# A change to a kernel

A Trainium2 kernel in Tile. Each change is traced through the code before it is run; then its result is given, and at the end why.

## The kernel

This version passes the check below. Parts that the changes do not touch are left out, as marked.

~~~python
import math
from contextlib import ExitStack
import concourse.bass as bass
import concourse.tile as tile
from concourse import mybir
from concourse._compat import with_exitstack
from concourse.masks import make_identity
F32 = mybir.dt.float32
BF = mybir.dt.bfloat16
I32 = mybir.dt.int32
F16 = mybir.dt.float16
U8 = mybir.dt.uint8
AF = mybir.ActivationFunctionType
ALU = mybir.AluOpType
AX = mybir.AxisListType
ET = mybir.EngineType
PSUM = bass.MemoryType.PSUM
P = 128
EPS = 1e-5
ALPHA, MU = 0.01, 2.5
ZS = MU * (1.0 - ALPHA) * math.sqrt(2.0)
GC = (1.0 - ALPHA) / ZS
LIN = ALPHA / GC
# ... lines 24 to 35 stand in the diff
SIGMA = 4.95
ROW = P + 1
BIG = 2047.0
ZP = 128
ROUND = 12582912.0
NOBIN_ROW = float(1 << 17)
@with_exitstack
def gnn_kernel(
    ctx: ExitStack,
    tc: tile.TileContext,
    x: bass.AP,
    src_row: bass.AP,
    src_col: bass.AP,
# ... lines 49 to 61 left out
):
    nc = tc.nc
    N, D = x.shape
    R, E = f_t.shape
    NT = E // P
    assert D == P and E % P == 0
    NB = (N + P - 1) // P
# ... lines 69 to 73 left out
    sups = chunks(NT, SUP)
    NS = len(sups)
    PER = SUP // GRP
    NG = (NT + GRP - 1) // GRP
    eps_of, left = [], NS
    for n in PARTS:
        n = min(n, left)
        if n:
            eps_of.append((NS - left, n))
            left -= n
    if left:
        eps_of[-1] = (eps_of[-1][0], eps_of[-1][1] + left)
    EPOCHS = len(eps_of)
    CAP, ZMIN = [], []
    for a, n in eps_of:
        last_groups = UNPAIRED / (SUP // GRP)
# ... lines 90 to 96 stand in the diff
        ZMIN.append(max(0, math.floor((n * SUP * P * P / N - dev) / ZP) * ZP) if len(ZMIN) < BUFS else 0)
    assert all(c <= CAP[k % BUFS] for k, c in enumerate(CAP)) and (EPOCHS - 1) // BUFS < GRP
    Q = [c // P for c in CAP]
    ROWS = 2 * max(Q)
    SPAN = [ROWS // q for q in Q]
    assert all(NB * c + P + max(CAP) + 2 * int(BIG) < NOBIN_ROW and c < BIG - 1 for c in CAP)
    const = ctx.enter_context(tc.tile_pool(name="const", bufs=1))
    dram = ctx.enter_context(tc.tile_pool(name="dram", bufs=1, space=bass.MemoryType.DRAM))
    HEAD = 4
    h_dram = dram.tile([N + P, 3 * D], BF, name="h_dram")
    h_head = dram.tile([HEAD * P, 3 * D], BF, name="h_head")
    rel_dram = dram.tile([1, E], U8, name="rel_dram")
    SPILL = P + int(BIG) + max(CAP)
    SPILLS = 2
    stores = [dram.tile([NB * CAP[k] + SPILLS * SPILL, ROW], F32, name=f"buf{k}") for k in range(min(BUFS, EPOCHS))]
    bufs = [stores[k % BUFS][0:NB * CAP[k], :] for k in range(EPOCHS)]
    wide = [stores[k % BUFS][0:NB * CAP[k] + SPILLS * SPILL, :] for k in range(EPOCHS)]
    tab = dram.tile([N + P, D], F32, name="tab")
    NEWS = 20
    BATCH = 6
    STACK = 6 * R
    w_parts = dram.tile([2 * (STACK + 3), P], BF, name="w_parts")
    f_parts = dram.tile([STACK * (NS - NEWS), SUP * P], BF, name="f_parts")
    ident = const.tile([P, P], F32, name="ident")
    eps = const.tile([P, 1], F32, name="eps")
    nc.vector.memset(eps, EPS)
    pcol = const.tile([P, 1], F32, name="pcol")
    nc.gpsimd.iota(pcol, pattern=[[0, 1]], base=0, channel_multiplier=1,
                   allow_small_or_imprecise_dtypes=True)
    prow = const.tile([P, 1], F32, name="prow")
# ... lines 127 to 141 left out
    ones_h = const.tile([P, P], F16, name="ones_h")
    rest_h = const.tile([P, P], F16, name="rest_h")
    assert NB % 2 == 0
    twos_h = const.tile([P, P], F16, name="twos_h")
    def early_constants():
        nc.vector.memset(onesb, 1.0)
        nc.vector.memset(ones_h, 1.0)
        nc.vector.tensor_copy(rest_h[:, :NB], irow[:, :NB])
        nc.vector.tensor_scalar(lift, ident, BIG, None, op0=ALU.mult)
        nc.vector.scalar_tensor_tensor(tri, irow, pcol, lift, op0=ALU.is_gt, op1=ALU.add)
# ... lines 152 to 158 left out
    EARLY = eps_of[-SENT_LAST][0]
    kept_tile = EARLY * SUP
    ix_kept = const.tile([P, NT - kept_tile], I32, name="ix_kept")
    kept_rows = dram.tile([P, NT - kept_tile, ROW], F32, name="kept_rows")
    assert NB <= 256
# ... lines 164 to 178 left out
    w1s = const.tile([P, P], BF, name="w1s")
    wls = const.tile([P, P], BF, name="wls")
# ... lines 181 to 183 left out
    drow = const.tile([P, SPILLS * EPOCHS], F32, name="drow")
    CB = 2
    zero = const.tile([ZP, CB * max(c - z for c, z in zip(CAP[:BUFS], ZMIN)) * ROW // ZP], F32, name="zero")
    cleans = [(b, n) for b, n in chunks(NB - 1, CB)] + [(NB - 1, 1)]
    def clear(k, c, engine):
        b, n = cleans[c]
        if b == NB - 1:
            m = CAP[k] * ROW // ZP
            rows = bufs[k][b * CAP[k]:(b + 1) * CAP[k], :].rearrange("(p s) r -> p (s r)", p=ZP)
# ... lines 193 to 195 left out
        m = (CAP[k] - ZMIN[k]) * ROW // ZP
        rows = bufs[k][b * CAP[k]:(b + n) * CAP[k], :].rearrange("(b c) r -> b c r", c=CAP[k])[:, ZMIN[k]:, :]
# ... lines 198 to 201 left out
    mv = const.tile([P, NB, 2], F32, name="mv")
    rstd = const.tile([P, NB], F32, name="rstd")
    down = const.tile([P, NB], F32, name="down")
    def stats(pool, b):
        st = pool.tile([P, 6], F32, name="st")
        nc.vector.bn_stats(st, x_sb[:, b, :])
        nc.vector.bn_aggr(mv[:, b, :], st)
    def deviations(a, b):
        nc.scalar.activation(rstd[:, a:b], mv[:, a:b, 1], AF.Sqrt, bias=eps)
        scaled_means(a, b)
    def scaled_means(a, b):
        nc.vector.reciprocal(rstd[:, a:b], rstd[:, a:b])
        nc.vector.scalar_tensor_tensor(down[:, a:b], mv[:, a:b, 0], -1.0, rstd[:, a:b], op0=ALU.mult, op1=ALU.mult)
    def rows_of_h(b, n, xn, xt, left, hs, psum):
        def scaled(a, m):
            for j in range(a, min(n, a + m)):
                nc.vector.tensor_scalar(xn[:, j], x_sb[:, b + j, :], rstd[:, b + j:b + j + 1], down[:, b + j:b + j + 1],
                                        op0=ALU.mult, op1=ALU.add)
# ... lines 220 to 223 left out
        def turned():
            pt = kept[0] = psum("pt")
            for j in range(n):
                nc.tensor.transpose(pt[:, j, :], xn[:, j], ident)
# ... lines 228 to 255 left out
    whole = (NB - 1) // GRP * GRP
# ... lines 257 to 271 left out
    def half(unit, po, ge):
        w = width(unit)
        nc.tensor.matmul(po[:, :w], w_o1, agg[:, unit[0] * P:unit[0] * P + w], start=True, stop=True)
        nc.scalar.activation(ge[:, :w], po[:, :w], AF.Gelu, scale=ZS / LIN, bias=bz)
    def bent(unit, po, ge, sm):
        w = width(unit)
        nc.vector.tensor_add(sm[:, :w], po[:, :w], ge[:, :w])
# ... lines 279 to 289 left out
    with tc.tile_pool(name="ld", bufs=4) as ld, \
            tc.tile_pool(name="edge", bufs=2) as edge, \
            tc.tile_pool(name="cnt", bufs=3) as cnt, \
            tc.tile_pool(name="msg", bufs=9) as msg, \
            tc.tile_pool(name="row", bufs=4) as rowp, \
            tc.tile_pool(name="ps1", bufs=1, space=PSUM) as ps1, \
            tc.manual_schedule(engines={ET.PE, ET.DVE, ET.Activation, ET.SP}):
        marks = ps1.tile([P, GRP * P], F32, name="irow_ps")
# ... lines 298 to 301 left out
        fbufs = [ld.tile([P, SUP * P], F32, name=f"f{i}", bufs=1) for i in range(NF)]
        def fill(i, engine):
            engine.memset(fbufs[i], 1.0)
        FEW = 10 * SUP
        def parts_tile():
            return edge.tile([P, GRP, 3, D], BF, name="hs")
        early = (eps_of[0][1] + 3) * PER
        banks = ["pg0", "pg1"]
        pu_names = ["pu"]
        def bank(name):
            banks.append(banks.pop(0))
            return ps1.tile([P, GRP, P], F32, name=banks[-1])
# ... lines 314 to 316 left out
        def rounded(to, sf, between):
            nc.vector.tensor_scalar(between, sf, 1.0 / P, -(P - 1) / (2.0 * P), op0=ALU.mult, op1=ALU.add)
            nc.vector.tensor_scalar(between, between, ROUND, None, op0=ALU.add)
            nc.vector.tensor_scalar(to, between, -ROUND, None, op0=ALU.add)
        def head_of(c, bank=bank):
            a, n = c * CH, min(CH, NT - c * CH)
            s0, m = a // GRP, (n + GRP - 1) // GRP
            rw = rowp.tile([P, ROWS, ROW], F32, name="rw").rearrange("p q r -> p (q r)")
# ... lines 325 to 365 left out
            def limits():
                nc.vector.tensor_reduce(lh[:, 0, c:c + 1], rel, op=ALU.min, axis=AX.X)
                nc.vector.tensor_reduce(lh[:, 1, c:c + 1], rel, op=ALU.max, axis=AX.X)
            def bounded():
                most = edge.tile([1, 1], F32, name="most")
                nc.vector.tensor_reduce(most, base_f[:, :early], op=ALU.max, axis=AX.X)
# ... lines 372 to 375 left out
            def placed():
                nc.vector.scalar_tensor_tensor(lo_b[:, a + z:a + n], hi_b[:, a + z:a + n], -float(P), sf[:, z:],
                                               op0=ALU.mult, op1=ALU.add)
# ... lines 379 to 384 left out
        met = const.tile([P, 2 * MOST_PAIRS], F16, name="met")
        h_first = met.bitcast(BF)[:, :3 * D].rearrange("p (b k d) -> p b k d", b=1, k=3)
# ... lines 387 to 394 left out
        nc.sync.dma_start(fbufs[0][0:R, :], f_t[:, 0:SUP * P])
# ... lines 396 to 406 left out
        nc.gpsimd.dma_start(h_dram[NB * P:N + P, :], zero[:N + P - NB * P, 0:3 * D // 2].bitcast(BF))
# ... lines 408 to 427 left out
        flow, rest_of = [], list(range(EARLY, NS))
        start, gap = eps_of[1][0], (eps_of[5][0] - eps_of[1][0]) // (NS - EARLY)
        for s in range(EARLY):
            flow.append(s)
            if s >= start and (s - start) % gap == gap - 1 and rest_of:
                flow.append(rest_of.pop(0))
# ... lines 434 to 440 left out
        epoch = [k for k, (a, n) in enumerate(eps_of) for _ in range(n)]
        first = {a * PER: k for k, (a, n) in enumerate(eps_of)}
        loaded, onehot, bins_of, slots, hidden, taken = {}, {}, {}, {}, {}, {}
        paired, host, wanting, since_pair = {}, {}, [], 0
        ends_of = [(a + n) * PER - 1 for a, n in eps_of]
        for p, g in enumerate(seq):
            if g // PER >= EARLY:
                continue
            since_pair += 1
            if wanting and p >= wanting[0][0] + 5:
                host[g] = wanting.pop(0)[1]
                assert epoch[g // PER] == epoch[host[g] // PER]
            elif (since_pair >= (math.floor, math.ceil)[len(paired) % 2](EVERY[epoch[g // PER]])
                  and (epoch[g // PER] or p >= FIRST_PAIRED) and seq[p - 1] // PER < EARLY and g + UNPAIRED < ends_of[epoch[g // PER]]):
                paired[g] = len(paired)
                wanting.append((p, g))
# ... lines 457 to 466 stand in the diff
                return
            t0, nt = sups[s]
            e0, n = t0 * P, nt * P
            if place_of[s] >= NEWS:
                i = place_of[s] - NEWS
                whole = fbufs[(NEWS + i // 2) % NF].bitcast(BF)
                if i % 2 == 0 and i < 2 * NF:
                    nc.vector.memset(whole[96:P, :], 1.0)
                fb = whole[:, i % 2 * SUP * P:(i % 2 + 1) * SUP * P]
                r0 = (s - NEWS) * STACK
                nc.sync.dma_start(fb[0:STACK, :n], f_parts[r0:r0 + STACK, :n])
                loaded[s] = (fb,)
                targets(s)
# ... lines 480 to 486 left out
        def targets(s):
            t0, nt = sups[s]
            e0, n = t0 * P, nt * P
            rb = ld.tile([P, SUP * P], U8, name="rbc", bufs=3)
            nc.sync.dma_start(rb[:, :n], rel_dram[:, e0:e0 + n].to_broadcast([P, n]))
            loaded[s] += (rb,)
            if s < FEW // SUP:
# ... lines 494 to 496 left out
        def window(s):
            hw = ld.tile([P, PER, D], BF, name="hw")
# ... lines 499 to 505 left out
        def pick_part(g):
# ... lines 507 to 509 left out
            if i == 0:
                onehot[s] = edge.tile([P, SUP * P], BF, name="oh", bufs=3)
            o, n = i * GRP * P, groups[g][1] * P
            oh = onehot[s][:, o:o + n]
            if i == 1 and epoch[s] == 0 and s >= NEWS + 2:
                nc.vector.tensor_scalar(oh, loaded[s][1][:, o:o + n], prow, None, op0=ALU.is_equal)
                return
            nc.scalar.activation(oh, loaded[s][1][:, o:o + n], AF.Abs, bias=pneg if s < FEW // SUP else nrow)
            nc.scalar.activation(oh, oh, AF.Relu, scale=-1.0, bias=onesb[:, 0:1])
# ... lines 519 to 521 left out
        def tiles_of(k):
            g = eps_of[k][0] * PER
            return sum(groups[i][1] for i in range(g, min(g + eps_of[k][1] * PER, NG)))
        rings = [cnt.tile([P, n, NB], F16, name=f"so{i}", bufs=1) for i, n in enumerate((16, 9))]
        free = [0, 0]
        marked, doubled = {}, {}
        def ones_tile():
            return cnt.tile([P, 2 * GRP * P], F16, name="eo", bufs=2)
        def double(s, engine):
# ... lines 531 to 533 left out
            to = doubled[s] = cnt.tile([P, SUP, 2], F16, name="ed")
# ... lines 535 to 539 left out
        def mark_bins(s):
            t, n = sups[s]
            eo = ones_tile()[:, :SUP * NB].rearrange("p (j b) -> p j b", b=NB)
            es = cnt.tile([P, SUP // 2, NB], F16, name="es", bufs=1)
# ... lines 544 to 548 left out
            nc.vector.tensor_tensor(es[:, :m], eo[:, 0:2 * m:2], eo[:, 1:2 * m:2], op=ALU.add)
            marked[s] = (eo, es)
        def starts_tile():
            assert max(n for _, n in eps_of) * SUP <= GRP * P
            return cnt.tile([P, GRP * P], F32, name="hic", bufs=2)
        def places_of_counts(g, n):
            kept = s_of(g) >= EARLY
# ... lines 556 to 558 left out
        def bins(g):
# ... lines 560 to 565 left out
            if g in first:
                k = first[g]
                m = FEW if g == 0 else tiles_of(k)
                if s_of(g) < EARLY:
                    begins[k] = (t, starts_tile())
                else:
                    begins[k] = (t, cnt.tile([P, eps_of[k][1] * SUP], F32, name=f"hic{k}", bufs=1))
                nc.vector.tensor_scalar(begins[k][1][:, :m], hi_b[:, t:t + m], float(CAP[k]), -BIG, op0=ALU.mult, op1=ALU.add)
            k = epoch[s]
            assert n in (1, GRP) and (n == GRP or not (g in pair_no or g in host))
            own = marked[s][0][:, i * GRP:i * GRP + n]
            two = marked[s][1][:, i * GRP // 2:(i * GRP + n) // 2]
            ring, a, then = places_of_counts(g, 1 if g in pair_no or n == 1 else 3 if g in host else 2)
# ... lines 579 to 581 left out
            if g in pair_no:
                nc.vector.scalar_tensor_tensor(then, two[:, 0], 2.0, before, op0=ALU.mult, op1=ALU.add)
            elif n == 1:
                nc.vector.tensor_add(then, before, own[:, 0])
            else:
# ... lines 587 to 589 left out
                if g in host:
                    lot = cnt.tile([P, NB], F16, name="el")
# ... lines 592 to 594 left out
            if g == LATE_END:
                nc.vector.tensor_copy(so_end, then)
            bins_of[g] = (own, ring[:, a:a + 3], lot, then)
        def rows_of_bins(k):
            if row_of.get("k") != k:
                row_of["k"] = k
                nc.vector.tensor_scalar(bin_row, irow_ps[:, :NB], float(CAP[k]), -BIG, op0=ALU.mult, op1=ALU.add)
        bin_row, row_of = mv.rearrange("p b s -> p (b s)")[:, :NB], {}
        counts = {}
        def counts_bank():
            bank_of = ps1.tile([P, GRP * P], F32, name="pc")
            m = (GRP + 1) * NB
            return bank_of[:, :m].rearrange("p (j b) -> p j b", b=NB), bank_of[:, m:m + GRP + 1]
        def count(g):
# ... lines 609 to 612 left out
            pc, sl = counts_bank()
            def part(to, by, of, start=False, stop=False):
                nc.tensor.matmul(to, by, of, start=start, stop=stop, skip_group_check=True)
            if g in pair_no:
                part(pc[:, :n], tri2, own, start=True)
                part(pc[:, 1:n:2], twos_h, own[:, 0:n:2])
                part(pc[:, :n], ones_h, since[:, 0].unsqueeze(1).to_broadcast([P, n, NB]), stop=True)
            elif n == 1:
                part(pc[:, :n], tri, own, start=True)
                part(pc[:, :n], ones_h, since[:, 0:1], stop=True)
            else:
                part(pc[:, :n], tri, own, start=True)
                part(pc[:, 1:n:2], ones_h, own[:, 0:n:2])
                part(pc[:, :n].rearrange("p (u v) b -> p u v b", v=2), ones_h,
                     since[:, 0:2].unsqueeze(2).to_broadcast([P, 2, 2, NB]), stop=lot is None)
                if lot is not None:
                    part(pc[:, n], tri, lot)
                    part(pc[:, n], ones_h, since[:, 2], stop=True)
            counts[g] = pc, sl
            if g + 1 == BY:
                pt = ps1.tile([P, GRP * P], F32, name="ph")[:, :NB]
                nc.tensor.matmul(pt, ones_h, after, start=True, stop=True)
                mm = cnt.tile([P, 2], F32, name="mm")
                nc.vector.tensor_reduce(mm[:, 0:1], pt[:, :NB - 1], op=ALU.max, axis=AX.X)
                nc.vector.tensor_scalar(bad[:, 3:4], mm[:, 0:1], float(ZMIN[0]), None, op0=ALU.is_gt)
            if (g + 1 in first or g + 1 == NG) and g != LATE_END:
                limits_of(epoch[g // PER], after)
        def limits_of(k, after):
                pt = ps1.tile([P, GRP, P], F32, name="ph")[:, 0, :NB]
                nc.tensor.matmul(pt, ones_h, after, start=True, stop=True)
                mm = cnt.tile([P, 2], F32, name="mm")
                nc.vector.tensor_reduce(mm[:, 0:1], pt, op=ALU.max, axis=AX.X)
                nc.vector.tensor_reduce(mm[:, 1:2], pt[:, :NB - 1], op=ALU.min, axis=AX.X)
                i = 4 + 2 * k
                nc.vector.tensor_scalar(bad[:, i:i + 1], mm[:, 0:1], float(CAP[k]), None, op0=ALU.is_gt)
                nc.vector.tensor_scalar(bad[:, i + 1:i + 2], mm[:, 1:2], float(ZMIN[k]), None, op0=ALU.is_lt)
        def read(g):
# ... lines 650 to 652 left out
            pc, sl = counts.pop(g)
            nc.vector.tensor_reduce(sl[:, :n], pc[:, :n], op=ALU.max, axis=AX.X)
            slots[g] = sl
        def number(g):
# ... lines 657 to 660 left out
            if s_of(g) < EARLY:
                ix = cnt.tile([P, GRP + 1], I32, name="ix", bufs=12)
# ... lines 663 to 665 left out
            taken[g] = ix
            if g in pair_no:
                key = cnt.tile([P, GRP], F32, name="key") if g in paired else late_keys[:, late_pairs.index(g)]
                nc.vector.scalar_tensor_tensor(key, sl[:, :n], BIG + CAP[k] - 2, hic[:, t - t0:t - t0 + n],
                                               op0=ALU.min, op1=ALU.add)
                keys_of[g] = key
                if g not in paired:
                    nc.scalar.activation(ix[:, :2], key[:, :2], AF.Copy)
                return
            nc.vector.scalar_tensor_tensor(ix[:, :n], sl[:, :n], BIG + CAP[k] - 1, hic[:, t - t0:t - t0 + n],
                                           op0=ALU.min, op1=ALU.add)
            if g in host:
                nc.vector.scalar_tensor_tensor(ix[:, GRP:], sl[:, GRP:], BIG + CAP[k] - 1, left_of[host[g]][1],
# ... lines 679 to 685 stand in the diff
        def match(g):
            kt, key = matched[g], keys_of.pop(g)
            pp = edge.tile([P, 6 * P], F32, name="mt", bufs=2)
            o = 2 * pair_no[g]
            for i in range(2):
                nc.vector.scalar_tensor_tensor(pp[:, i * 2 * P:(i + 1) * 2 * P].rearrange("p (j e) -> p j e", j=2),
                                               kt[:, :2 * P].rearrange("p (j e) -> p j e", j=2), key[:, 2 + i:3 + i],
                                               onesb.unsqueeze(1).to_broadcast([P, 2, P]),
                                               op0=ALU.is_equal, op1=ALU.mult, accum_out=met[:, o + i:o + i + 1])
            matched[g] = (kt, pp)
        def rank_left(g):
            kt, i = matched[g][0], 2 * pair_no[g]
            at_ = kt[:, 2 * P:2 * P + 2]
            nc.tensor.matmul(at_, tri, met[:, i:i + 2], start=True, stop=False, skip_group_check=True)
            nc.tensor.matmul(at_[:, 1:2], ones_h, met[:, i:i + 1], start=False, stop=True, skip_group_check=True)
        def place_left(g):
            kt, pp = matched[g]
            at_ = cnt.tile([P, 2], F32, name="at")
            nc.vector.tensor_tensor(at_, spot, kt[:, 2 * P:2 * P + 2], op=ALU.subtract)
            nc.vector.tensor_tensor(pp[:, 4 * P:].rearrange("p (j e) -> p j e", j=2),
                                    irow_ps.unsqueeze(1).to_broadcast([P, 2, P]),
                                    at_.unsqueeze(2).to_broadcast([P, 2, P]), op=ALU.is_equal)
        left_at = {}
        def number_left(g):
            (po, at_), i = left_at.pop(g), SPILLS * epoch[s_of(g)] + pair_no[g] % SPILLS
            nc.vector.tensor_scalar(at_, po, NOBIN_ROW, drow[:, i:i + 1], op0=ALU.add, op1=ALU.min)
        def permute(g):
            pp, cd = matched.pop(g)[1], apart_of.pop(g)
            po = ps1.tile([P, GRP * P], F32, name="pt")
            for j in range(3):
                w = ROW + 1 if j == 2 else ROW
                for i in range(2):
                    o = (4 + i if j == 2 else 2 * i + j) * P
# ... lines 719 to 727 stand in the diff
            nc.scalar.activation(ms[:, 1::2, :], po[:, :o].rearrange("p (j r) -> p j r", j=2)[:, :, 0:ROW], AF.Copy)
            nc.scalar.activation(lt, po[:, o:o + ROW + 1], AF.Copy)
            left_of[g] = (lt[:, :ROW], at_)
        units_of = {}
        def new(g):
            return place_of[s_of(g)] >= NEWS
        def by_edge(g):
            return new(g) and s_of(g) < EARLY
        def hide(g):
            if g >= NG:
                return
            n = groups[g][1] * P
            o = g % PER * GRP * P
            pu = ps1.tile([P, GRP * P], F32, name=pu_names[0])
            pu_names.append(pu_names.pop(0))
            nc.tensor.matmul(pu[:, :n], w1s if new(g) else w_f1, loaded[g // PER][0][:, o:o + n], start=True, stop=True)
            units_of[g] = pu
        def bend(g):
# ... lines 746 to 748 left out
            ge = edge.tile([P, GRP * P], F32, name="ge")
            nc.scalar.activation(ge[:, :n], units_of[g][:, :n], AF.Gelu, scale=ZS)
            hidden[g] = ge
        def smooth(g):
# ... lines 753 to 758 left out
            sm = edge.tile([P, GRP * P], F32, name="sm", bufs=3)
            nc.vector.scalar_tensor_tensor(sm[:, :n], units_of.pop(g)[:, :n], LIN, hidden[g][:, :n],
                                           op0=ALU.mult, op1=ALU.add)
            hidden[g] = sm
        rows_of = {}
        def gather(g):
# ... lines 765 to 768 left out
            oh, hw = onehot[g // PER], loaded[g // PER][2]
            ph = ps1.tile([P, GRP * P], F32, name="ph")
            if by_edge(g):
                for j in range(groups[g][1]):
                    a = o + j * P
                    nc.tensor.matmul(ph[:, j * P:(j + 1) * P], oh[:3 * WIN, a:a + P], hw[:3 * WIN, g % PER, :],
# ... lines 775 to 777 left out
            if g // PER < FEW // SUP:
                for q in range(3):
                    nc.tensor.matmul(ph[:, :n], hw[:, q * D:(q + 1) * D], oh[:, o:o + n], start=(q == 0), stop=(q == 2))
            else:
                nc.tensor.matmul(ph[:, :n], hw[:3 * WIN, g % PER, :], oh[:3 * WIN, o:o + n], start=True, stop=True)
            rows_of[g] = ph
        def take(g):
# ... lines 785 to 787 left out
            hg = edge.tile([P, GRP * P], F32, name="hg")
# ... lines 789 to 798 left out
        def weigh(g):
# ... lines 800 to 802 left out
            pw = ps1.tile([P, GRP * P], F32, name="pw")
            pws[g] = pw
            if not new(g):
                nc.tensor.matmul(pw[:, :n], w_f2, hidden.pop(g)[:, :n], start=True, stop=True)
                return
            ge, fb, o = hidden.pop(g), loaded[g // PER][0], g % PER * GRP * P
            if not by_edge(g):
                nc.tensor.matmul(pw[:, :n], w_f2, ge[:, :n], start=True, stop=False)
                nc.tensor.matmul(pw[:, :n], wls, fb[:, o:o + n], start=False, stop=True)
                return
            for a in range(0, n, P):
                nc.tensor.matmul(pw[:, a:a + P], ge[:, a:a + P], w_f2, start=(a == 0), stop=False, skip_group_check=True)
            for a in range(0, n, P):
                nc.tensor.matmul(pw[:, a:a + P], fb[:, o + a:o + a + P], wls, start=False, stop=(a + P == n),
                                 skip_group_check=True)
        mixed = {}
        def mix(g):
# ... lines 820 to 822 left out
            if by_edge(g):
                t, n = groups[g]
                ms = msg.tile([P, GRP, ROW], F32, name="ms")
                pw, hg = pws.pop(g), rows_of.pop(g)
                if g in paired:
                    k = epoch[s_of(g)]
                    m, t0, hic = k // BUFS, *begins[k]
                    cd = msg.tile([P, 2, ROW + 1], F32, name="cd", bufs=2)
                    pw, hg = [v.rearrange("p (j f) -> p j f", f=P) for v in (pw, hg)]
                    nc.scalar.activation(taken[g][:, :2], keys_of[g][:, :2], AF.Copy)
                    nc.vector.tensor_tensor(cd[:, :, 0:P], pw[:, 2:], hg[:, 2:], op=ALU.mult)
                    nc.vector.tensor_tensor(ms[:, 0::2, 0:P], pw[:, :2], hg[:, :2], op=ALU.mult)
                    for to, a in ((cd, t + 2), (ms[:, 0::2], t)):
# ... lines 836 to 839 left out
                    nc.scalar.activation(cd[:, :, P + 1], hic[:, t + 2 - t0:t + 4 - t0], AF.Identity, bias=shift)
                    apart_of[g] = cd
                    mixed[g] = ms
                    return
                nc.vector.tensor_tensor(ms[:, :n, 0:P], pw.rearrange("p (j f) -> p j f", f=P)[:, :n],
# ... lines 845 to 848 left out
            mt = edge.tile([P, 6 * P], F32, name="mt", bufs=2)[:, :GRP * P]
# ... lines 850 to 853 left out
            nc.vector.scalar_tensor_tensor(mt[:, :n], pws.pop(g)[:, :n], b2, rows_of.pop(g)[:, :n],
                                           op0=ALU.add, op1=ALU.mult)
            mixed[g] = mt
        def turn(g):
# ... lines 858 to 860 left out
            pt = ps1.tile([P, GRP, P], F32, name="pt")
            mt = mixed.pop(g)
            for j in range(n):
                if s_of(g) < EARLY:
                    nc.tensor.transpose(pt[:, j, :], mt[:, j * P:(j + 1) * P], ident)
                else:
                    nc.tensor.matmul(pt[:, j, :], mt[:, j * P:(j + 1) * P], w_o1, start=True, stop=True)
            mixed[g] = pt
        def send(g):
# ... lines 870 to 873 left out
            ms = msg.tile([P, GRP, ROW], F32, name="ms")
            places_in(g, ms)
            pt = mixed.pop(g)
            for j in range(n):
                nc.scalar.activation(ms[:, j, 0:P], pt[:, j], AF.Copy, scale=w_sb[:, t + j:t + j + 1])
            if s_of(g) >= EARLY:
# ... lines 880 to 889 left out
        def scatter(g, ms):
            ix = taken.pop(g)
            if g in pair_no:
# ... lines 893 to 901 left out
        def scatter_rows(g, rows, ix):
                k = epoch[g // PER]
                i = nc.gpsimd.indirect_dma_start(
                    out=(wide if g in host or g in pair_no else bufs)[k][:, :],
                    out_offset=bass.IndirectOffsetOnAxis(ap=ix, axis=0), in_=rows, in_offset=None)
# ... lines 907 to 914 left out
        for k in range(EPOCHS):
            cs = list(range(-(-NB // SPAN[k])))
            order_of.append(cs if k < EPOCHS - 1 else cs[-1:] + cs[:-1])
        def behind(k, c, n):
            i = order_of[k].index(c) + n
            return order_of[k][i] if i < len(order_of[k]) else None
        def fetch(k, c):
# ... lines 922 to 925 left out
            rw = rowp.tile([P, ROWS, ROW], F32, name="rw")
            nc.sync.dma_start(rw[:, :n * Q[k]].rearrange("p (b q) r -> p b (q r)", b=n),
                              bufs[k][b * CAP[k]:(b + n) * CAP[k], :].rearrange("(b p q) r -> p b (q r)", b=n, p=P))
# ... lines 929 to 941 left out
        def add(k, b, q):
            g = b % GRP
            c, i = b // SPAN[k], b % SPAN[k]
            if q == 0 and g == 0:
                pgs[0] = bank("pg") if pu_names == ["pu"] else ps1.tile([P, GRP, P], F32, name="pg0")
# ... lines 947 to 953 left out
            if i == SPAN[k] - 1 or b == NB - 1:
                rows_in.pop(c), sel.pop(c)
                assert len(asked) == min(AHEAD, len(order_of[k]))
                fetch(k, behind(k, c, AHEAD))
            if g == GRP - 1 or b == NB - 1:
# ... lines 959 to 964 left out
                if k == EPOCHS - SENT_LAST - 1:
                    plain.append(dst)
# ... lines 967 to 969 left out
        def fold():
            dst = plain.pop(0)
            w = dst.shape[1]
            po = ps1.tile([P, GRP * P], F32, name=("pu", "ph")[len(folded) % 2])
            nc.tensor.matmul(po[:, :w], w_o1, dst, start=True, stop=True)
            nc.scalar.activation(dst, po[:, :w], AF.Copy)
            folded.append(w)
# ... lines 977 to 982 left out
        def ask(k, n):
            for c in order_of[k][len(asked):min(AHEAD, len(asked) + n)]:
                fetch(k, c)
                asked.append(c)
        def parts(upto):
            nonlocal done
            from_here = done
            while done < upto:
# ... lines 991 to 994 left out
                add(summing, b, q)
                done += 1
        LANDED = 7
        def times(k):
            if k <= EPOCHS - SENT_LAST - 1:
                return LANDED, LANDED + 1, LANDED + 2
            return (1, 1, 2) if k == EPOCHS - SENT_LAST else (0, 0, 0)
        def spilled(k):
            if k >= EPOCHS - SENT_LAST - 1:
# ... lines 1004 to 1006 left out
        def few_places():
            nc.vector.scalar_tensor_tensor(lo_b[:, 0:FEW], hi_b[:, 0:FEW], -float(P), ssf, op0=ALU.mult, op1=ALU.add)
        def other_starts():
            m = tiles_of(0)
            nc.vector.tensor_scalar(begins[0][1][:, FEW:m], hi_b[:, FEW:m], float(CAP[0]), -BIG, op0=ALU.mult, op1=ALU.add)
# ... lines 1012 to 1021 left out
        def single_bank(name):
            return ps1.tile([P, GRP, P], F32, name=name)
        onehot[0] = edge.tile([P, SUP * P], BF, name="oh", bufs=3)
        loaded[0] = (fbufs[0], None, h_first.rearrange("p b k d -> p (b k d)"))
        pu, pw, ph, pt = [ps1.tile([P, GRP * P], F32, name=name) for name in ("pu", "pw", "ph", "pt")]
        ge, hg = [edge.tile([P, GRP * P], F32, name=name) for name in ("ge", "hg")]
        sm = edge.tile([P, GRP * P], F32, name="sm", bufs=3)
        mt = edge.tile([P, 6 * P], F32, name="mt", bufs=2)[:, :GRP * P]
        ms = msg.tile([P, GRP, ROW], F32, name="ms")
        few = edge.tile([FEW, P], U8, name="few", bufs=1)
        rw = rowp.tile([P, ROWS, ROW], F32, name="rw")
        normed, turned, shorn, product, first_part, other_parts, first_copy, first_rest, *_ = rows_of_h(
            0, 1, *[rw[:, j * GRP:(j + 1) * GRP, 0:P] for j in range(3)], h_first,
            lambda name: {"pt": pt, "ph": ph}[name].rearrange("p (j e) -> p j e", j=GRP))
# ... lines 1036 to 1041 left out
        def bend_cut(o, w):
            nc.scalar.activation(ge[:, o:o + w], pu[:, o:o + w], AF.Gelu, scale=ZS)
        def smooth_cut(o, w):
            nc.vector.scalar_tensor_tensor(sm[:, o:o + w], pu[:, o:o + w], LIN, ge[:, o:o + w], op0=ALU.mult, op1=ALU.add)
# ... lines 1046 to 1050 left out
        def weigh_cut(o, w):
            nc.tensor.matmul(pw[:, o:o + w], w_f2, sm[:, o:o + w], start=True, stop=True)
        def mix_cut(o, w):
            nc.vector.scalar_tensor_tensor(mt[:, o:o + w], pw[:, o:o + w], b2, hg[:, o:o + w], op0=ALU.add, op1=ALU.mult)
# ... lines 1055 to 1092 left out
        nc.scalar.activation(w_f2, w_f2, AF.Copy, scale=GC)
# ... lines 1094 to 1173 left out
        def rows_unit(b, n):
            rw = rowp.tile([P, ROWS, ROW], F32, name="rw")
            between = rw[:, 0:GRP, 0:P]
            parts_of = rw[:, GRP:].rearrange("p q r -> p (q r)")[:, :GRP * 3 * D // 2].bitcast(BF)
            return dict(enumerate(rows_of_h(b, n, x_sb[:, b:b + n, :], between, between,
                                            parts_of.rearrange("p (n k d) -> p n k d", k=3, d=D),
                                            lambda name: single_bank({"pt": "pg0", "ph": "pg1"}[name]))))
        PIECE = 12
        timetable = []
        def due(t, f):
            timetable.append((t, len(timetable), f))
        DUE_BY = 3 * (eps_of[0][1] * PER - 13)
# ... lines 1186 to 1188 left out
        for i, (a, n) in enumerate(chunks(NB - HEAD, PIECE)):
            due(1 + i * LOADS, lambda a=a, n=n: old_piece(HEAD + a, n))
            for b in range(n):
                due(1 + LAG + i * LOADS + b * LOADS / PIECE, lambda b=HEAD + a + b: stats(edge, b))
# ... lines 1193 to 1237 left out
        def chores(g):
            nonlocal cleared, at_first, work, done, lo, hi, summing, spill, begun
            k = epoch[g // PER]
            g0, ng = eps_of[k][0] * PER, min(eps_of[k][1] * PER, NG - eps_of[k][0] * PER)
# ... lines 1242 to 1265 left out
            if i == begins_at:
                assert done == len(work)
# ... lines 1268 to 1280 left out
        def stacked_weights():
            W = rowp.tile([P, ROWS, P], F32, name="se", bufs=2).rearrange("p q r -> p (q r)")
            w1t, lin, r = [W[:, i * P:(i + 1) * P] for i in range(3)]
            three = [W[:, (3 + 2 * i) * P:(3 + 2 * i) * P + 3 * P // 2].bitcast(BF).rearrange("p (k f) -> p k f", k=3)
# ... lines 1285 to 1289 left out
            def for_pairs():
                nc.vector.scalar_tensor_tensor(tri2, irow_ps, pcol, tri, op0=ALU.is_gt, op1=ALU.add)
                nc.vector.memset(twos_h, 2.0)
                nc.vector.tensor_sub(rest_h, ones_h, tri)
                nc.vector.memset(shift, -NOBIN_ROW)
                for i in range(2):
                    nc.vector.tensor_scalar(spot[:, i:i + 1], pcol, float(i * P), None, op0=ALU.add)
                for i in range(SPILLS * EPOCHS):
                    past = NB * CAP[i // SPILLS] + i % SPILLS * SPILL
                    nc.vector.tensor_scalar(drow[:, i:i + 1], pcol, float(past), None, op0=ALU.add)
# ... lines 1300 to 1328 left out
        HALF = SUP * P // 2
        def splitting(s0, c, h, early_one):
            m, n = R * c, sups[s0 + c - 1][1] * P
            assert c == 1 or n == SUP * P
            w = min(HALF, n - h * HALF)
            box = {}
            def asked():
                if early_one:
                    W = rowp.tile([P, ROWS, P], F32, name="se", bufs=2).rearrange("p q r -> p (q r)")
                    box["f"], flat = W[:, 0:HALF], W[:, HALF:HALF + 3 * HALF // 2].bitcast(BF)
                else:
                    box["f"] = edge.tile([P, GRP * P], F32, name="sm", bufs=3)
# ... lines 1341 to 1344 left out
                e = s0 * SUP * P
# ... lines 1346 to 1363 left out
        for a, b in ((NEWS, EARLY), (EARLY, NS - 1), (NS - 1, NS)):
            for o, c in chunks(b - a, BATCH):
                for h in range(2):
                    blocks.append((2 * (place_of[a + o] - 3) - 12, a + o, c, h))
# ... lines 1368 to 1372 left out
        assert blocks[0][0] >= 14 and blocks[1][0] >= 19, blocks[:4]
        for at_step, s0, c, h in blocks:
            for i, f in enumerate(splitting(s0, c, h, at_step < eps_of[1][0] * PER - 8)):
                todo.setdefault(at_step + (0, 5, 6, 7, 8, 9)[i], []).append(f)
        for i, f in enumerate(stacked_weights()):
            todo.setdefault(10 + i, []).append(f)
        k = 0
        SOON, SLACK, AHEAD_FROM = 10, 40, 44
        for p in range(len(seq)):
            g = seq[p]
            s = g // PER
            if p == (FEW // SUP - 3) * PER:
                assert not opening
            if p % PER == 0:
                load(sup_at(p // PER + 3))
            if s < EARLY:
# ... lines 1389 to 1394 left out
            if p >= SLACK:
                if by_edge(g) and g not in paired:
                    send(g)
                if at(p - 1) in paired:
# ... lines 1399 to 1411 left out
            if at(p + 1) in paired:
                spread_keys(at(p + 1))
            mix(at(p + 1))
            if g in paired:
                permute(g)
            if at(p + 1) in paired:
# ... lines 1418 to 1434 left out
            if g in paired:
# ... lines 1436 to 1447 left out
            if p == eps_of[1][0] * PER:
                assert not timetable
# ... lines 1450 to 1453 left out
            if p > SLACK and at(p - 1) in paired:
# ... lines 1455 to 1458 left out
            if at(p + 1) in paired:
# ... lines 1460 to 1464 left out
            assert k == 0 or not timetable
        assert not todo and by_edge(seq[-1])
        pu_names[:] = ["pu"]
        wanted = units
        def homes():
# ... lines 1470 to 1480 left out
            for name in ("hg", "sm", "hg", "sm", "sm"):
                yield edge.tile([P, GRP * P], F32, name=name, bufs=3 if name == "sm" else 2)
            yield zero[:, 0:GRP * P]
            yield edge.tile([P, 6 * P], F32, name="mt", bufs=2)[:, :GRP * P]
        places = homes()
        rows_got = []
        def old(n):
            if n < len(wanted):
                xr = next(places).rearrange("p (b d) -> p b d", b=GRP)
                old_rows(wanted[n], xr, nc.sync)
                rows_got.append((wanted[n], xr))
        def biased(n):
            if 0 <= n < len(wanted):
                with_bias(*rows_got[n], nc.vector)
        back = {}
        def refill(g):
            if g < NG:
                t, n = groups[g]
# ... lines 1499 to 1505 stand in the diff
                    mixed[g] = back[g]
# ... lines 1507 to 1518 stand in the diff
            nc.vector.tensor_reduce(ends[:, 0:1], lh[:, 0], op=ALU.min, axis=AX.X)
            nc.vector.tensor_reduce(ends[:, 1:2], lh[:, 1], op=ALU.max, axis=AX.X)
            nc.vector.tensor_scalar(bad[:, 0:1], ends[:, 0:1], 0.0, None, op0=ALU.is_lt)
            nc.vector.tensor_scalar(bad[:, 1:2], ends[:, 1:2], float(WIN - 1), None, op0=ALU.is_gt)
            bs = const.tile([P, 1], F32, name="bs")
            nc.vector.tensor_reduce(bs, bad, op=ALU.add, axis=AX.X)
            pn = ps1.tile([P, GRP * P], F32, name="pc")[:, 0:1]
            nc.tensor.matmul(pn, onesb, bs, start=True, stop=True)
            nbad = const.tile([P, 1], I32, name="nbad")
            nc.vector.tensor_copy(nbad, pn)
            return nbad
        since, of_left, ranks = [so_end], {}, {}
        def count_left(g):
            i = late_pairs.index(g)
            so = rings[1][:, i % 8]
            rows_of_bins(epoch[s_of(g)])
            nc.vector.scalar_tensor_tensor(so, bin_row, left_of[g][1], since[0], op0=ALU.is_equal, op1=ALU.add)
            pc, _ = of_left[g] = counts_bank()
            pc = pc[:, 0]
            nc.tensor.matmul(pc, tri, so, start=True, stop=False, skip_group_check=True)
            nc.tensor.matmul(pc, rest_h, since[0], start=False, stop=True, skip_group_check=True)
            since[0] = so
        def place_of_left(g):
            k = epoch[s_of(g)]
            pc, sl = of_left.pop(g)
            nc.vector.tensor_reduce(sl[:, 0:1], pc[:, 0], op=ALU.max, axis=AX.X)
            ix = ranks[g] = cnt.tile([P, GRP + 1], I32, name="ix", bufs=12)
            nc.vector.scalar_tensor_tensor(ix[:, 0:1], sl[:, 0:1], BIG + CAP[k] - 1, left_of[g][1],
                                           op0=ALU.min, op1=ALU.add)
        g1 = EARLY * PER
        assert epoch[-1] // BUFS == GRP - 1 and (epoch[s_of(g1)] - 1) // BUFS != 1
# ... lines 1550 to 1552 left out
        for g in range(g1, NG):
            k = chores(g)
            refill(g + 4)
            if g + 2 in late_pairs:
                spread_keys(g + 2)
                match(g + 2)
            if g + 1 in late_pairs:
                permute(g + 1)
                take_pairs(g + 1)
            scatter(g, back.pop(g))
            if g - 3 in late_pairs:
                scatter_rows(g - 3, left_of.pop(g - 3)[0], ranks.pop(g - 3)[:, 0:1])
            parts(lo + (hi - lo) // 2)
# ... lines 1566 to 1577 stand in the diff
            if g - g1 >= 2:
                old(g - g1 - 2)
            biased(g - g1 - 10)
        k = EPOCHS - 1
        parts(len(work))
        flag = nc.values_load(nbad[0:1, 0:1], min_val=0, max_val=P * 64)
        assert Q[k] == 1 and ROWS >= 3 * GRP
        thirds = {"rw": {}, "se": {}}
        own = marks_of(k)
        latest = {}
        def third(name, i, shape):
            if i % 3 == 0:
                latest[name] = rowp.tile(shape, F32, name=name, **({"bufs": 2} if name == "se" else {}))
            return latest[name][:, i % 3 * GRP:i % 3 * GRP + units[i][1]]
        def fetch_unit(i):
            if i < len(units):
                b, n, _ = units[i]
                rw = thirds["rw"][i] = third("rw", i, [P, ROWS, ROW])
                nc.sync.dma_start(rw, bufs[k][b * CAP[k]:(b + n) * CAP[k], :].rearrange("(b p) r -> p b r", p=P))
# ... lines 1597 to 1604 left out
        def summed_up(i):
            n, rw, se = units[i][1], thirds["rw"].pop(i), thirds["se"].pop(i)
            pg = ps1.tile([P, GRP, P], F32, name=("pg0", "pg1")[i % 2])
# ... lines 1608 to 1611 left out
        def bend_unit(i):
            w = width(units[i])
            ge = edge.tile([P, GRP * P], F32, name="ge")
            nc.scalar.activation(ge[:, :w], part_of(units[i]), AF.Gelu, scale=ZS / LIN, bias=bz)
            sm = bent_of[i] = edge.tile([P, SUP * P], BF, name="oh", bufs=3).bitcast(F32)
            engine = nc.gpsimd if units[i][1] == GRP else nc.vector
            engine.tensor_add(sm[:, :w], part_of(units[i]), ge[:, :w])
        def rest_unit(i):
            if 0 <= i < len(units):
                out_of[i] = ps1.tile([P, GRP, P], F32, name=("pu", "ph", "pw", "pt")[i % 4])
                rest(units[i], bent_of.pop(i), out_of[i])
        def store_unit(i):
# ... lines 1624 to 1626 left out
            assert was == unit
            ys = msg.tile([P, GRP, ROW], F32, name="ms")[:, :, 0:P]
# ... lines 1629 to 1639 left out
        for i in range(len(units)):
# ... lines 1641 to 1644 left out
            late_one = units[i][1] < GRP
            if not late_one:
# ... lines 1647 to 1650 left out
            if late_one:
# ... lines 1652 to 1655 left out
    with tc.If(flag > 0):
        with tc.tile_pool(name="gl", bufs=1) as gl, tc.tile_pool(name="gps", bufs=1, space=PSUM) as gps:
# ... lines 1658 to 1664 left out
            nc.vector.tensor_scalar(drop, pcol, float(N), None, op0=ALU.add)
            before = gl.tile([P, P], F32, name="before")
# ... lines 1667 to 1669 left out
            with tc.For_i(0, NT, 1) as t:
# ... lines 1671 to 1677 left out
                h3 = gl.tile([P, 3 * D], BF, name="gh3")
                nc.gpsimd.indirect_dma_start(
                    out=h3, out_offset=None, in_=h_dram[:, :],
                    in_offset=bass.IndirectOffsetOnAxis(ap=dc_i[:, 0:1], axis=0))
# ... lines 1682 to 1698 left out
                ge = gl.tile([P, P], F32, name="gge")
                nc.scalar.activation(ge, pu, AF.Gelu, scale=ZS)
                sm = gl.tile([P, P], F32, name="gsm")
                nc.vector.scalar_tensor_tensor(sm, pu, LIN, ge, op0=ALU.mult, op1=ALU.add)
                pw = gps.tile([P, P], F32, name="gpw")
                nc.tensor.matmul(pw, onesb[0:1], b2row, start=True, stop=False)
                nc.tensor.matmul(pw, sm, w_f2, start=False, stop=True)
                ms = gl.tile([P, P], F32, name="gms")
                nc.vector.tensor_mul(ms, pw, hg)
# ... lines 1708 to 1716 left out
                nc.gpsimd.indirect_dma_start(
                    out=tab[:, :], out_offset=bass.IndirectOffsetOnAxis(ap=ix[:, 0:1], axis=0),
                    in_=su, in_offset=None, compute_op=ALU.add)
            for b, n in chunks(NB, GRP):
                pt = gps.tile([P, GRP * P], F32, name="gpt")
                w = min(N, (b + n) * P) - b * P
                for j in range(n):
# ... lines 1724 to 1726 left out
                    nc.tensor.transpose(pt[:, j * P:j * P + rows], at[:rows], ident[:rows, :rows])
                nc.vector.tensor_copy(agg[:, b * P:b * P + w], pt[:, :w])
        with tc.tile_pool(name="gfin", bufs=1) as fin, tc.tile_pool(name="gfps", bufs=1, space=PSUM) as fps:
            for unit in units:
                xr, ys = fin.tile([P, GRP, P], F32, name="xr"), fin.tile([P, GRP, P], F32, name="ys")
                ge, sm = fin.tile([P, GRP * P], F32, name="fge"), fin.tile([P, GRP * P], F32, name="fsm")
# ... lines 1733 to 1735 left out
                half(unit, po, ge)
                bent(unit, po, ge, sm)
# ... lines 1738 to 1764 left out
def kernel(**inputs):
# ... lines 1766 to 1769 left out
    args = [nc.dram_tensor(k, v.shape, mybir.dt.from_np(v.dtype), kind="ExternalInput").ap()
            for k, v in arrays.items()]
    args.append(nc.dram_tensor("out_0", arrays["in_x"].shape, F32, kind="ExternalOutput").ap())
# ... lines 1773 to 1776 left out
~~~

## The check

Each version is built for the chip and then run in the instruction-level simulator with its race detector on. The run must end, and the outputs must be finite and agree with the reference within bounds. A version can fail by a data race, a semaphore race, a deadlock, NaN or inf, wrong values, a read of memory that it has not written, or a refusal by the build. The simulator fills memory that was never written with NaN and refuses most reads of bytes that still belong to an earlier tile. Tile gives a tile its slot at its first write; tiles of one tag take their slots in the order in which the code first writes them, while other ready work may be reordered; a deadlock over slots is found when the kernel is built.

## Change 1, to the kernel above

~~~diff
--- before.py
+++ after.py
@@ -24,12 +24,13 @@
 SUP = 8
 GRP = 4
 WIN = 42
-PARTS = (60, 58, 58, 58, 47, 37, 27, 23, 16, 7)
-EVERY = (4, 3, 3, 3, 3, 3, 3, 3)
+PARTS = (59, 58, 58, 58, 47, 37, 27, 24, 16, 7)
+EVERY = (3,) * 8
 UNPAIRED = 10
 MOST_PAIRS = 224
-FIRST_PAIRED = 80
-LATE_EVERY = 3
+FIRST_PAIRED = 50
+LATE_OF = 2, 3
+LATE_FREE = 6
 WIDER = 0.17
 SENT_LAST = 2
 BUFS = 3
@@ -90,7 +91,10 @@
         paired = n - last_groups if 0 < len(CAP) < len(eps_of) - 1 else 0
         if not CAP:
             paired = max(0, n - last_groups - FIRST_PAIRED / (SUP // GRP))
-        every = LATE_EVERY if len(CAP) >= len(eps_of) - SENT_LAST else EVERY[len(CAP)]
+        late_one = len(CAP) >= len(eps_of) - SENT_LAST
+        every = LATE_OF[1] / LATE_OF[0] if late_one else EVERY[len(CAP)]
+        if late_one and paired:
+            paired = n - LATE_FREE / (SUP // GRP)
         mean = (n + WIDER * paired / every) * SUP * P * P / N
         dev = SIGMA * math.sqrt((n + 2 * WIDER * paired / every) * SUP * P * P / N)
         CAP.append(math.ceil((mean + dev) / P) * P)
@@ -457,10 +461,11 @@
                 since_pair = 0
         assert not wanting
         LATE_END = eps_of[-1][0] * PER - 1
-        late_pairs = list(range(EARLY * PER + LATE_EVERY - 1, LATE_END - 3, LATE_EVERY))
+        late_pairs = [g for g in range(EARLY * PER + 2, LATE_END - 3) if (g - EARLY * PER) % LATE_OF[1] >= LATE_OF[1] - LATE_OF[0]]
         pair_no = {g: i for i, g in enumerate(list(paired) + late_pairs)}
         assert 2 * len(pair_no) <= met.shape[1]
-        late_keys = const.tile([P, len(late_pairs), GRP], F32, name="late_keys")
+        assert len(late_pairs) * GRP <= NB
+        late_keys = mv.rearrange("p b s -> p (b s)")[:, NB:NB + len(late_pairs) * GRP].rearrange("p (g j) -> p g j", j=GRP)
         so_end = const.tile([P, NB], F16, name="so_end")
         def load(s):
             if s >= NS:
@@ -679,7 +684,7 @@
                                                op0=ALU.min, op1=ALU.add)
         keys_of, left_of, matched, apart_of = {}, {}, {}, {}
         def spread_keys(g):
-            kt = ps1.tile([P, GRP * P], F32, name="pt")
+            kt = ps1.tile([P, GRP * P], F32, name="pt" if g in paired else "pw")
             for j in range(2):
                 nc.tensor.transpose(kt[:, j * P:(j + 1) * P], keys_of[g][:, j:j + 1].to_broadcast([P, P]), ident)
             matched[g] = kt
@@ -719,9 +724,17 @@
                     nc.tensor.matmul(po[:, j * (ROW + 1):j * (ROW + 1) + w], pp[:, o:o + P], cd[:, i, :w],
                                      start=(i == 0), stop=(i == 1))
             matched[g] = po
+        late_lefts = []
+        def late_left(g):
+            i = late_pairs.index(g) % LATE_LEFTS
+            if len(late_lefts) <= i // 3:
+                late_lefts.append(edge.tile([P, GRP * P], F32, name="ge"))
+            o = i % 3 * (ROW + 1)
+            return late_lefts[i // 3][:, o:o + ROW + 1]
+        LATE_LEFTS = 6
         def take_pairs(g):
             po, ms, k = matched.pop(g), mixed[g], epoch[s_of(g)]
-            lt = cnt.tile([P, ROW + 1], F32, name="lt", bufs=3)
+            lt = cnt.tile([P, ROW + 1], F32, name="lt", bufs=3) if g in paired else late_left(g)
             at_ = cnt.tile([P, 1], F32, name="lat")
             o = 2 * (ROW + 1)
             left_at[g] = (lt[:, ROW:], at_)
@@ -1499,7 +1512,8 @@
                 back[g] = msg.tile([P, GRP, ROW], F32, name="ms")
                 if g in pair_no:
                     t0, hic = begins[epoch[s_of(g)]]
-                    cd = apart_of[g] = msg.tile([P, 2, ROW + 1], F32, name="cd", bufs=2)
+                    cd = edge.tile([P, SUP * P], BF, name="oh", bufs=3).bitcast(F32)[:, :2 * (ROW + 1)]
+                    cd = apart_of[g] = cd.rearrange("p (j r) -> p j r", j=2)
                     nc.sync.dma_start(back[g][:, 0::2, :], kept_rows[:, t - kept_tile:t - kept_tile + 2, :])
                     nc.sync.dma_start(cd[:, :, 0:ROW], kept_rows[:, t - kept_tile + 2:t - kept_tile + 4, :])
                     nc.scalar.activation(cd[:, :, P + 1], hic[:, t + 2 - t0:t + 4 - t0], AF.Identity, bias=shift)
@@ -1507,12 +1521,12 @@
                     return
                 nc.sync.dma_start(back[g][:, :n, :], kept_rows[:, t - kept_tile:t - kept_tile + n, :])
         def flag_formed():
-            few_met = ps1.tile([P, GRP * P], F32, name="pc")[:, :2 * len(pair_no)]
-            nc.tensor.matmul(few_met, ones_h, met[:, :2 * len(pair_no)], start=True, stop=True)
-            sums = mv.rearrange("p b s -> p (b s)")[:, :len(pair_no)]
-            nc.vector.tensor_reduce(sums, few_met.rearrange("p (g i) -> p g i", i=2), op=ALU.add, axis=AX.X)
+            few_met = ps1.tile([P, GRP * P], F32, name="pc")[:, :len(pair_no)]
+            by_pair = met[:, :2 * len(pair_no)].rearrange("p (g i) -> p g i", i=2)
+            for i in range(2):
+                nc.tensor.matmul(few_met, ones_h, by_pair[:, :, i], start=(i == 0), stop=(i == 1))
             least_met = const.tile([P, 1], F32, name="least_met")
-            nc.vector.tensor_reduce(least_met, sums, op=ALU.min, axis=AX.X)
+            nc.vector.tensor_reduce(least_met, few_met, op=ALU.min, axis=AX.X)
             i = 4 + 2 * EPOCHS
             nc.vector.tensor_scalar(bad[:, i:i + 1], least_met, float(P), None, op0=ALU.is_lt)
             ends = const.tile([P, 2], F32, name="ends")
@@ -1566,12 +1580,12 @@
             if g + 2 in late_pairs:
                 rank_left(g + 2)
                 place_left(g + 2)
+            if g - 1 in late_pairs:
+                place_of_left(g - 1)
             if g in late_pairs:
                 number_left(g)
                 count_left(g)
             parts(hi)
-            if g - 1 in late_pairs:
-                place_of_left(g - 1)
             if g == LATE_END:
                 limits_of(epoch[s_of(g)], since[0])
                 nbad = flag_formed()
~~~

### Trace

1. The hunks in order.
 - PARTS is re-cut, still summing to 391. EVERY becomes 3 throughout and FIRST_PAIRED 50. Late pairing becomes two groups of every three.
 - The capacity estimate for late epochs changes.
 - `late_pairs` is denser. `late_keys` moves into `mv` columns NB onward.
 - `spread_keys` of a late group takes bank `pw` instead of `pt`.
 - The late left row lives in one of two held `ge` tiles, three per tile.
 - `cd` in `refill` takes tag `oh` (3 slots) instead of `cd` (2).
 - `flag_formed` accumulates two matmuls and drops `sums` in `mv`.
 - `place_of_left(g - 1)` moves before `number_left(g)` and `count_left(g)`.

2. Sizes. N is not printed, but `Q[k] == 1` for a 7-part epoch and `(GRP + 1) * NB` fitting a bank suggest N = 12500, NB = 98, NS = 391, NG = 782. One super-chunk then puts 131072/12500 = 10.49 rows in a bin.
 - Epoch 0: paired 59-5-25 = 29; mean 635.9, dev 126.5, so CAP is 768.
 - Epochs 1 to 3: mean 639.7, dev 128.2, sum 767.9, so 768. Epoch 3 therefore fits `CAP[k % BUFS]`.
 - Epoch 7: about 345, so 384. Epoch 8: paired 13, every 1.5; 183.2 + 69.8 = 253, so 256. Epoch 9: about 116, so 128 and Q = 1.
 ROWS = 12 satisfies `ROWS >= 3 * GRP`. ZMIN stays 384, so `zero` does not grow. A bin outside the limits only raises `bad`, which leads to the fallback.

3. Pair counts. EARLY = 368, g1 = 736, LATE_END = 767. `late_pairs` is 738, 740, 741, 743, 744, and so on to 761, 762: 17 groups, and 17*4 = 68 <= 98. Early pairs come to about 19 + 3*35 + 28 + 21 + 15 + 13 = 201. The total of about 218 gives about 436 columns against 448 in `met`. Away from the interleaved late super-chunks, pairs fall at one residue mod 3 and hosts 5 later at another, so there the branches do not starve each other. The margin survives shifts by one or two.

4. Does a pair at p = 50 meet unready constants? `for_pairs` is in `stacked_weights`, queued at `10 + i`. The list's length is left out, but it starts 40 steps earlier. `h_first` aliases `met` and serves supers 0 to 9 only, so its reads in program order precede `match`. The `timetable` already overlapped pairs from p = 80 in the old version, and its row units use pg0 and pg1, not the pair banks.

5. `late_keys` in `mv`: columns 98..165 of 196. `bin_row` holds 0..97, which is disjoint. Stats writes end by `assert not timetable` at p = 118. The first late super enters the flow after s = 67, position about 136. Each key is written by `number` (four columns) before `spread_keys` reads it. Dropping `sums` also removes the old overwrite of `bin_row`.

6. Late loop, iteration g = 739, where 740 and 741 are pairs. `spread_keys(741)` writes kt in `pw`; `match(741)` writes pp, the second `mt` slot, while pp(740) is live. `permute(740)` takes `pt`. Then `rank_left(741)` writes kt and `place_left(741)` reads it. With kt in `pt`, po(740) would have waited for kt(741); `pw` separates them. The last `weigh` results are consumed by `mix` before this loop, and `pw` returns only in `rest_unit`. In iteration 740, `spread_keys(742)` is skipped and `permute(741)` finds its pp.

7. Can the `mt` slots deadlock? `homes()` yields one `mt` tile, last of the printed ones. With 27 units the last `old(26)` is at g = 764, after `match(762)` at 760. Even with one slot left, `match(g+2)` on DVE would wait for `permute(g+1)` on PE, which needs nothing from it: no cycle.

8. `oh` slots: `refill(g + 4)` creates cd, and `permute` in iteration g+3 ends it. Live at once are the pairs among g+1..g+4, at most three (740, 741, 743), equal to `bufs=3`. The next waits only for a permute of an earlier iteration. Bytes: 1024 BF gives 512 F32, and 260 are used. Columns 0..128 come by DMA and 129 from ACT, so all of `cd[:, i, :w]` is written. Whether the unseen start of `homes()` holds an `oh` or `ge` tile is not printed; the `oh` tag is used again in `bend_unit`.

9. `ge` slots: index mod 6; a tile is appended at 0 and at 3; offsets 0, 130, 260, end 390 <= 512. The left row of pair j is written in iteration g_j - 1 and read last by `scatter_rows` in g_j + 3. Pair j+6 writes in about g_j + 8, ordered by the tile's own tracking. `bend_unit` comes after the last read at g = 765, so the slots return.

10. `pc` has one slot. Iteration 741: `place_of_left(740)` reads pc, then `count_left(741)` writes a fresh one. In the old order the second would have needed the slot before the read was issued; the move closes that. `since[0]` still advances in pair order, `rings[1][:, i % 8]` needs only the previous entry, and `lat` with 3 buffers holds at most two. At LATE_END no pair is open.

11. `flag_formed`: about 218 fp32 columns lie in one bank. First matmul start, second stop over the same columns gives the same sum as the old reduce. The operands are F16 in SBUF, the moving one at step 2, both legal. DVE takes one PSUM input.

12. Do the spill rows collide? `number_left` uses `pair_no % SPILLS`, so pairs j and j+2 share a region and are now 3 groups apart instead of 6. Early epochs already ran 6 apart with two regions. The ordering of scatters is in the left-out lines after `indirect_dma_start`; it stays open, and no printed line shows a loss.

13. Weighing. Each denser-pairing collision (pt, pc, cd, left rows) has a matching change. The riskiest new access is pc under consecutive pairs, closed by the moved `place_of_left(g - 1)`; next are the three `oh` slots, exactly enough. What remains is unseen scatter ordering and unseen `homes()` tiles. The forecast is a pass.

Verdict before the run: it passes the check (chance of passing: 73 in 100).

### Result

The version failed with a data race.

~~~text
RaceCondition: Single-core race (core 0)
WRITE(buf2_65) without proper synchronization with prior op WRITE(buf2_65) that updates DMASW4_49 to 5584, but this WRITE only waited on DMASW4_49 >= 5568. Both are SDMA packets (numbered per (queue, engine) ring, over the whole run, in the order their producers registered them): prior is packet #2788 on SWDGE queue 0 (qPoolDynamic) engine 8; current is packet #2794 on SWDGE queue 0 (qPoolDynamic) engine 8: same ring (engine 8), but no packet from #2788 up to (not including) #2794 carries DMB or WB, and a bit on the later packet itself orders nothing before it. Remedy: DMB or WB on the earlier [cut]
Prior Instruction I-64004 :  PL DMACopy wait:S[DVE_49]>=7643 out=[dt.float32@buf2_65_set:[[129, 30974], [1, 129]]] in=[dt.float32@ge_63787_set:[[512, 128], [1, 129]], dt.int32@ix_63907_set:[[5, 128], [1, 1]], R[Pool_last_index_64002]] queue=qPoolDynamic mode=Copy oob_is_err=True cce_op=AluOpType.bypass single_packet=False ant_dge_precooked=False  update:S[DMASW4_49]+=16
Current Instruction I-64157 :  PL DMACopy wait:S[DVE_49]>=7664 out=[dt.float32@buf2_65_set:[[129, 30974], [1, 129]]] in=[dt.float32@ge_63787_set+260:[[512, 128], [1, 129]], dt.int32@ix_64059_set:[[5, 128], [1, 1]], R[Pool_last_index_64155]] queue=qPoolDynamic mode=Copy oob_is_err=True cce_op=AluOpType.bypass single_packet=False ant_dge_precooked=False  update:S[DMASW2_49]+=16
~~~

## Trying a fix

Step 12 left this open. The view of `buf2_65` has 30974 rows, which is 98*256 + 2*2943, so this is epoch 8. Both sources lie in `ge_63787`, at columns 0 and 260: left rows j and j+2 of `late_pairs`. Equal `pair_no % SPILLS` gives both one spill region, now three groups apart instead of six. DMASW4 was known only to 5568, while the prior write brings it to 5584. A repair must separate close spill writes; four regions put the next use six groups away again.

~~~diff
--- before.py
+++ after.py
@@ -112,5 +112,5 @@
     rel_dram = dram.tile([1, E], U8, name="rel_dram")
     SPILL = P + int(BIG) + max(CAP)
-    SPILLS = 2
+    SPILLS = 4
     stores = [dram.tile([NB * CAP[k] + SPILLS * SPILL, ROW], F32, name=f"buf{k}") for k in range(min(BUFS, EPOCHS))]
     bufs = [stores[k % BUFS][0:NB * CAP[k], :] for k in range(EPOCHS)]
~~~

Pairs sharing a region become j and j+4, six groups apart as before, with at least ten scatters between them against six in the message. Three regions would leave some pairs four groups apart. The last region starts at row 84093 at most, below NOBIN_ROW = 131072. `drow` grows by 80 bytes per partition, less than the removed `late_keys`. The risk is that the left-out ordering of scatters does not cover this distance, or that another race was hidden. Chance of passing: 77 in 100.

The patched version passed the check.

The run confirms that four regions clear the reported race at this spacing; nothing ran on a chip. It adds no wait, so it cures by distance and rests on unprinted ordering. "At least ten scatters between them against six": nine printed calls stand between, and six is the packet distance, five between. It costs 5886 more DRAM rows per buffer and 20 `drow` columns; a completion wait in `scatter_rows` is another cure.

## Why change 1 failed

The deciding rule, from the message and the Trainium skill's DMA page: the same ring, with no DMB or WB from the earlier packet up to the later, does not order two writes; a wait for the full completion count does. What ordered the old spacing is likely the reuse of one of the eight software DMA lanes, since the later of two left scatters on one region was at least the eighth scatter after the earlier. That is inferred, not run.

On a chip either write may land last, but only in dump rows: `fetch` reads `bufs`, below `NB * CAP[k]`, and epoch 8 is the last user of buf2. Outputs are likely unharmed; not run.

The trace in hindsight. Step 12 stood on the fault and let it go: "no printed line shows a loss". It looked for lost data, whereas the check fails on any two unordered writes to the same bytes. It also took "Early epochs already ran 6 apart" as comfort, though that shows only that six is safe.

The printed code offered most of the count. Between the left scatters of 738 and 741 stand four printed calls: `scatter` for 742, 743 and 744 and the left scatter of 740. The message's packet numbers leave room for five packets; the body of `scatter` for a pair is not fully printed. The old spacing put at least seven calls between two left scatters on one region, and the patched version puts nine. `drow`, `number_left` and `place_of_left` show that empty lanes of both pairs land in one region.

Step 13 then claimed that "Each denser-pairing collision (pt, pc, cd, left rows) has a matching change"; the spill regions had none. Step 2's CAP of 256 for epoch 8 is confirmed by the message. Step 3's 201 early pairs were estimated, with part of `seq` unprinted, and remain unchecked.

To carry over. When a change issues indirect scatters more densely, recount every modulo-indexed dump region in DRAM as well as the on-chip slots: two writes that may touch the same bytes of a region must be ordered by a completion wait, one that another instruction brings included; the check asks for this even on one ring and even if nobody reads the rows.
